# A change to a kernel

A Trainium2 kernel in raw Bass for eight cores. Each change is traced through the code before it is run; then its result is given, and at the end why.

## The inputs

From the reference program:

~~~python
kernel_name = 'mk_seq_postln_d1_jaxref_r8_d8bcbc'
_drawn_inputs = setup_inputs
def setup_inputs(seed: int=0):
    np.random.seed(seed)
    _w = jnp.asarray
    def _L0_attn_setup():
        import jax, jax.numpy as jnp
        import numpy as np
        NUM_HEADS = 16
        key = jax.random.key(seed)
        ks = jax.random.split(key, 5)
        B, S, D = (2, 256, 128)
        q = jax.random.normal(ks[0], (B, S, D), dtype=jnp.float32)
        k = jax.random.normal(ks[1], (B, S, D), dtype=jnp.float32)
        v = jax.random.normal(ks[2], (B, S, D), dtype=jnp.float32)
        in_w = jax.random.normal(ks[3], (3 * D, D), dtype=jnp.float32) * 0.02
        qkv_bias = jnp.zeros((3 * D,), dtype=jnp.float32)
        out_w = jax.random.normal(ks[4], (D, D), dtype=jnp.float32) * 0.02
        out_b = jnp.zeros((D,), dtype=jnp.float32)
        return {'q': q, 'k': k, 'v': v, 'in_w': in_w, 'qkv_bias': qkv_bias, 'out_w': out_w, 'out_b': out_b}
    _L0_attn_in = _L0_attn_setup()
    def _L0_ffn_setup():
        import jax, jax.numpy as jnp
        import numpy as np
        DIM = 128
        HIDDEN = 384
        SCALE = 1.0 / 127.0
        def _dequant(w_int, dtype):
            return w_int.astype(dtype) * jnp.asarray(SCALE, dtype)
        key = jax.random.key(seed)
        k_x, k_g, k_u, k_d = jax.random.split(key, 4)
        x = jax.random.normal(k_x, (4, 256, DIM), dtype=jnp.float32)
        w_gate = jax.random.randint(k_g, (HIDDEN, DIM), -127, 128, dtype=jnp.int32)
        w_up = jax.random.randint(k_u, (HIDDEN, DIM), -127, 128, dtype=jnp.int32)
        w_down = jax.random.randint(k_d, (DIM, HIDDEN), -127, 128, dtype=jnp.int32)
        return {'x': x, 'w_gate': w_gate, 'w_up': w_up, 'w_down': w_down}
    _L0_ffn_in = _L0_ffn_setup()
    _d = {'L0_attn_q': _L0_attn_in['q'], 'L0_attn_k': _L0_attn_in['k'], 'L0_attn_v': _L0_attn_in['v'], 'L0_attn_in_w': _L0_attn_in['in_w'], 'L0_attn_qkv_bias': _L0_attn_in['qkv_bias'], 'L0_attn_out_w': _L0_attn_in['out_w'], 'L0_attn_out_b': _L0_attn_in['out_b'], 'L0_ffn_w_gate': _L0_ffn_in['w_gate'], 'L0_ffn_w_up': _L0_ffn_in['w_up'], 'L0_ffn_w_down': _L0_ffn_in['w_down']}
    _x0 = _d['L0_attn_q']
    _d['L0_attn_q'] = jax.random.normal(jax.random.fold_in(jax.random.key(seed), 1), (8, 512, 128), dtype=_x0.dtype)
    del _x0
    return _d
def setup_inputs(seed=0):
    import zlib
    import numpy as np
    out = dict(_drawn_inputs(seed))
    spreads = {'L0_attn_qkv_bias': (0.0, 0.1), 'L0_attn_out_b': (0.0, 0.1)}
    factors = {'L0_attn_in_w': 8.0}
    for name, (base, spread) in spreads.items():
        noise = np.random.default_rng([zlib.crc32(name.encode()), seed]).standard_normal(out[name].shape)
        drawn = base * np.exp(spread * noise) if base else spread * noise
        out[name] = jnp.asarray(drawn.astype(out[name].dtype))
    for name, factor in factors.items():
        out[name] = (out[name] * factor).astype(out[name].dtype)
    return out
~~~

## The kernel

This version passes the check below. Parts that the changes do not touch are left out, as marked.

~~~python
from contextlib import ExitStack
import numpy as np
import concourse.bass as bass
from concourse import mybir
from concourse.bass_utils import run_bass_kernel_spmd
ALU = mybir.AluOpType
ACT = mybir.ActivationFunctionType
AX = mybir.AxisListType
F32 = mybir.dt.float32
BF16 = mybir.dt.bfloat16
I32 = mybir.dt.int32
NCORES = 8
P = 128
S = 512
D = 128
H = 16
HD = D // H
HID = 384
C = HID // P
J = 4
G = H // J
HALVES = 2
HALF = S // HALVES
NT = HALF // P
KT = S // P
UNITS = HALVES * G
TILES = NT * J
PAIRS = H // 2
SLOTS = 8
SHIFT_SLOTS = 2
WIDE_FROM = (UNITS - 2) * TILES
Q_PART, K_PART = (0, 0, 0, 1, 1, 2), (0, 1, 2, 0, 1, 0)
Q_SLOT, K_SLOT = (2, 5, 7), (2, 3, 4)
PARTS = 3
HEAD_ROWS = HD * SLOTS
SHIFT_ROWS = 2 * TILES
OROWS = 32
BANKS = 3
LEAD, GROWTH = 12, 5
DIRECT = (0,)
SPREAD_AT, FILL, WARM_STEPS = 9, 3, (1, 4)
SHIFT_AT, KEEP_SHIFT_AT, LAST_SHIFT_AT = 3, 1, 1
KEEP_AT, TURN_AT, FINISH_AT = 3, 6, 7
EPS = 1e-5
WEIGHT_SCALE = 1.0 / 127.0
SCORE_SCALE = 1.0 / float(HD) ** 0.5
TWO_ONES = float(np.uint32(0x3F803F80).view(np.float32))
WQ, WK, BIAS_Q, BIAS_K, ONES, FIRST = 0, P, 2 * P, 2 * P + 1, 2 * P + 2, 2 * P + 3
WV, WO, V_BIAS, IDENT, O_BIAS, LATER = 0, P, 2 * P, 3 * P, 4 * P, 4 * P + 1
def build_program():
    nc = bass.Bass("TRN2", target_bir_lowering=False)
    first_in = nc.dram_tensor("first_in", [P, FIRST], F32, kind="ExternalInput").ap()
    xT_in = nc.dram_tensor("xT_in", [P, S], F32, kind="ExternalInput").ap()
    later_in = nc.dram_tensor("later_in", [P, LATER], F32, kind="ExternalInput").ap()
    pick_in = nc.dram_tensor("pick_in", [P, 2, 2, PARTS, P], BF16, kind="ExternalInput").ap()
    ffn_in = nc.dram_tensor("ffn_in", [P, 3, HID], I32, kind="ExternalInput").ap()
    out = nc.dram_tensor("out", [S, D], F32, kind="ExternalOutput").ap()
    out_rows = out.rearrange("(h t p) d -> h p t d", h=HALVES, p=P)
    with ExitStack() as ctx:
        def sb(name, shape, dt=F32):
            return ctx.enter_context(nc.sbuf_tensor(name, shape, dt))
        def sem(name):
            return ctx.enter_context(nc.semaphore(name))
# ... lines 64 to 67 left out
        w_int = sb("w_int", [P, 3, HID], I32)
        w_ffn = sb("w_ffn", [P, 3, HID])
        eps = sb("eps", [P, NT])
        minus_half = sb("minus_half", [P, NT])
        q_rest, k_rest = sb("q_rest", [P, S]), sb("k_rest", [P, S])
        q_parts, k_parts = sb("q_parts", [P, SLOTS, S], BF16), sb("k_parts", [P, SLOTS, S], BF16)
# ... lines 74 to 76 left out
        primer = sb("primer", [P, 5])
        v_rows = sb("v_rows", [P, KT, P])
        v_ones = sb("v_ones", [P, G, KT, J, OROWS])
        neg_max = sb("neg_max", [P, 2, 2, TILES // 2])
        ident_bf = sb("ident_bf", [P, P], BF16)
# ... lines 82 to 85 left out
        o_raw = sb("o_raw", [P, 2, HALF])
        recip = sb("recip", [P, 2, NT, J])
        o_rows = sb("o_rows", [P, HALVES, NT, P])
        oT = sb("oT", [P, HALVES, HALF])
        xT_biased = sb("xT_biased", [P, S])
        x1, result = (sb(name, [P, HALVES, NT, P]) for name in ("x1", "result"))
        norm1, norm2 = ([sb(f"{name}{k}", [P, HALVES, NT, *width]) for name, width in
                         (("stats", (6,)), ("mean_var", (2,)), ("var_eps", ()), ("rstd", ()))] for k in (1, 2))
        x1T = sb("x1T", [P, HALVES, HALF])
        silu = sb("silu", [P, HALVES, C, HALF])
        hidden = sb("hidden", [P, HALVES, C, HALF])
        ps_a = ctx.enter_context(nc.psum_tensor("ps_a", [P, BANKS, S], F32))
        ps_b = ctx.enter_context(nc.psum_tensor("ps_b", [P, BANKS, S], F32))
        ps_o = ctx.enter_context(nc.psum_tensor("ps_o", [P, S], F32))
        ps_m = ctx.enter_context(nc.psum_tensor("ps_m", [P, S], F32))
# ... lines 101 to 115 left out
        k_filled = [sem(f"k_filled{p}") for p in range(PAIRS)]
        shift_filled = [sem(f"shift_filled{u}") for u in range(UNITS)]
        v_kept, v_filled = sem("v_kept"), sem("v_filled")
        w_scaled, x_bias_added = sem("w_scaled"), sem("x_bias_added")
        a_scored, a_reduced = sem("a_scored"), sem("a_reduced")
        max_split, shift_turned, shift_kept = sem("max_split"), sem("shift_turned"), sem("shift_kept")
        ident_made, spread_set = sem("ident_made"), sem("spread_set")
        b_scored, exp_done, pv_done = sem("b_scored"), sem("exp_done"), sem("pv_done")
        o_kept, o_turned, recip_made, o_rows_made = sem("o_kept"), sem("o_turned"), sem("recip_made"), sem("o_rows_made")
        rows_turned, rows_kept, out_made = sem("rows_turned"), sem("rows_kept"), sem("out_made")
        stats1, stats2, mv1, mv2 = sem("stats1"), sem("stats2"), sem("mv1"), sem("mv2")
        var1, var2, rstd1, rstd2 = sem("var1"), sem("var2"), sem("rstd1"), sem("rstd2")
        std1, std2 = sem("std1"), sem("std2")
        x1_made, x1T_made, x1T_kept = sem("x1_made"), sem("x1T_made"), sem("x1T_kept")
        gate_made, up_made, silu_done = sem("gate_made"), sem("up_made"), sem("silu_done")
        hidden_done, down_made = sem("hidden_done"), sem("down_made")
        result_made, stored = sem("result_made"), sem("stored")
        ident = later[:, IDENT:IDENT + P]
        y1 = ps_a[:, 0, 0:P], ps_a[:, 1, 0:P]
        y2 = (ps_a[:, 2, 0:P], ps_a[:, 2, P:2 * P]), y1
        gate_banks = ps_b[:, 0, :], ps_b[:, 1, :], ps_b[:, 2, :]
        up_banks = tuple(bank[:, HALF:2 * HALF] for bank in gate_banks), (ps_o[:, 0:HALF], ps_m[:, 0:HALF], ps_b[:, 0, HALF:2 * HALF])
        def b_bank(m):
            if m < WIDE_FROM or (m - WIDE_FROM) % (BANKS + 1) < BANKS:
                return ps_b[:, m % BANKS if m < WIDE_FROM else (m - WIDE_FROM) % (BANKS + 1), :]
            return ps_a[:, BANKS - 1, :]
        def b_bank_free(m):
            if m < WIDE_FROM + BANKS:
                return exp_done, m - BANKS + 1
            return (a_reduced, UNITS * TILES) if m == WIDE_FROM + BANKS else (exp_done, m - BANKS)
        def place(u):
            return divmod(u, G)
        def head(g, j):
            return (J * g + j) // 2, j % 2
        def scored_by(m):
            return min(UNITS * TILES, LEAD + m + min(m, GROWTH))
        block = ctx.enter_context(nc.Block())
        @block.sync
        def _(sp):
# ... lines 155 to 158 left out
            def fill_q(half, p):
                sp.dma_start(q_stack[:, half, p // 2, p % 2, :],
                             q_parts[2 * HD * p:2 * HD * (p + 1), :, HALF * half:HALF * (half + 1)]
                             ).then_inc(q_filled[half][p], 16)
            def fill_k(p):
                sp.dma_start(k_stack[:, p, :], k_parts[2 * HD * p:2 * HD * (p + 1), :, :]).then_inc(k_filled[p], 16)
            def fill_shift(u):
                half, g = place(u)
                sp.wait_ge(shift_kept, u)
                sp.dma_start(q_stack[0:P:HEAD_ROWS // 2, half, g, :, :].rearrange("c j s -> c (j s)"),
                             shift_parts[:, u % 2, :]).then_inc(shift_filled[u], 16)
# ... lines 170 to 193 left out
        def _(pe):
            pe.wait_ge(warm_set, 1)
            def keep_warm_in(bank, count):
                for _ in range(count):
                    pe.matmul(bank, warm[:, 0:P], warm[:, :], start=True, stop=True)
# ... lines 199 to 244 left out
            def score_b(m):
                u, b = divmod(m, TILES)
                (half, g), (kp, j) = place(u), divmod(b, J)
                p, hh = head(g, j)
                rows = slice(HEAD_ROWS * hh, HEAD_ROWS * (hh + 1))
                if b == 0:
                    pe.wait_ge(shift_filled[u], 2 if u in DIRECT else 16)
                if m >= BANKS:
                    pe.wait_ge(*b_bank_free(m))
                else:
                    pe.wait_ge(*((k_rested, 1), (k_rested, 2), (q_rested, 1))[m])
                for i in range(2):
# ... lines 257 to 259 left out
                last.then_inc(b_scored, 1)
            def weigh_values(u, kt):
                half, g = place(u)
                kp, i = divmod(kt, 2)
                if i == 0:
                    pe.wait_ge(exp_done, TILES * u + J * (kp + 1))
                if kt == 0:
                    pe.wait_ge(v_filled, g + 1)
                    if u == 0:
                        pe.wait_ge(q_rested, 2)
                    else:
                        pe.wait_ge(o_kept, u)
                for j in range(J):
                    last = pe.matmul(ps_o[OROWS * j:OROWS * (j + 1), 0:HALF], v_ones[:, g, kt, j, :],
                                     probs[:, u % 2, kp, j, HALF * i:HALF * (i + 1)], start=(kt == 0), stop=(kt == KT - 1))
                if i == 1:
                    last.then_inc(pv_done, 1)
            def turn_shift(u, free):
                pe.wait_ge(max_split, 2 * u + 2)
                pe.wait_ge(*free)
                if u in DIRECT:
                    for n in range(TILES // 2):
                        last = pe.matmul(ps_m[:, P * n:P * (n + 1)], max_spread[:, n, :], ident_bf[:, :],
                                         start=True, stop=True)
                else:
                    last = pe.matmul(ps_m[0:SHIFT_ROWS, 0:P], max_parts[:, u % 2, :, :, :]
                                     .rearrange("p h c n -> p (h c n)"), ident_bf[:, :], start=True, stop=True)
                last.then_inc(shift_turned, 1)
            def turn_outputs(u, free):
                pe.wait_ge(o_kept, u + 1)
                pe.wait_ge(*free)
                for t in range(NT):
                    last = pe.transpose(ps_m[:, t * P:(t + 1) * P], o_raw[:, u % 2, t * P:(t + 1) * P], ident)
                last.then_inc(o_turned, 1)
            def turn_rows(half, free):
                pe.wait_ge(o_rows_made, G * (half + 1))
                pe.wait_ge(*free)
                for t in range(NT):
                    last = pe.transpose(ps_m[:, t * P:(t + 1) * P], o_rows[:, half, t, :], ident)
                last.then_inc(rows_turned, 1)
            def residual_in(half, free):
                pe.wait_ge(x_bias_added, 1)
                pe.wait_ge(*free)
                for t in range(NT):
                    at = HALF * half + P * t
                    pe.matmul(y1[t], xT_biased[:, at:at + P], ident, start=True, stop=False)
            def project_out(half):
                pe.wait_ge(rows_kept, half + 1)
                for t in range(NT):
                    last = pe.matmul(y1[t], oT[:, half, t * P:(t + 1) * P], later[:, WO:WO + P], start=False, stop=True)
                last.then_inc(out_made, 1)
            def turn_x1(half, free):
                pe.wait_ge(x1_made, half + 1)
                pe.wait_ge(*free)
                for t in range(NT):
                    last = pe.transpose(ps_m[:, t * P:(t + 1) * P], x1[:, half, t, :], ident)
                last.then_inc(x1T_made, 1)
            def gate(half, c, free):
                pe.wait_ge(x1T_kept, half + 1)
                pe.wait_ge(w_scaled, 3)
                pe.wait_ge(*free)
                pe.matmul(gate_banks[c][:, 0:HALF], w_ffn[:, 0, c * P:(c + 1) * P], x1T[:, half, :],
                          start=True, stop=True).then_inc(gate_made, 1)
            def up(half, c, *free):
                for bank_free in free:
                    pe.wait_ge(*bank_free)
                pe.matmul(up_banks[half][c], w_ffn[:, 1, c * P:(c + 1) * P], x1T[:, half, :],
                          start=True, stop=True).then_inc(up_made, 1)
            def x1_in(half, t):
                pe.matmul(y2[half][t], ident, x1[:, half, t, :], start=True, stop=False)
            def down(half, c, t):
                pe.wait_ge(hidden_done, C * half + c + 1)
                last = pe.matmul(y2[half][t], hidden[:, half, c, t * P:(t + 1) * P],
                                 w_ffn[:, 2, c * P:(c + 1) * P], start=False, stop=(c == C - 1))
                if (c, t) == (C - 1, NT - 1):
                    last.then_inc(down_made, 1)
            for n in range(LEAD):
# ... lines 337 to 339 left out
                if n < LEAD - 1:
                    keep_warm_in(ps_b[:, BANKS - 1, :], 1 if n else 2)
                if n == SPREAD_AT:
                    pe.wait_ge(ident_made, 1)
                    turn_shift(0, (v_kept, 1))
            keep_warm_in(ps_b[:, BANKS - 1, :], FILL)
            pe.wait_ge(q_rested, 2)
            for m in range(UNITS * TILES):
                u, s = divmod(m, TILES)
                for n in range(scored_by(m), scored_by(m + 1)):
                    if WARM_STEPS[0] <= m < WARM_STEPS[1]:
                        keep_warm_in(ps_o[:, :], 1)
                    score_a(n)
                score_b(m)
                if s == 0 and u >= 1:
                    for kt in (0, 1):
                        weigh_values(u - 1, kt)
                if (u, s) == (G + 2, 1):
                    residual_in(0, (a_reduced, UNITS * TILES))
                if (u, s) == (G + 2, 2):
                    project_out(0)
                if (u, s) == (UNITS - 1, 1):
                    turn_x1(0, (o_rows_made, UNITS - 2))
                if s == (SHIFT_AT if u < G + 2 else LAST_SHIFT_AT) and u + 1 < UNITS:
                    turn_shift(u + 1, (shift_filled[0], 2) if u == 0 else (shift_kept, 1) if u == 1 else (o_rows_made, u - 1))
                if s == 3 and u >= 1:
                    for kt in (2, 3):
                        weigh_values(u - 1, kt)
                if (u, s) == (G + 1, 3):
                    turn_rows(0, (shift_kept, u + 1))
                if s == TURN_AT and 1 <= u < UNITS - 1:
                    turn_outputs(u - 1, (rows_kept, 1) if u == G + 1 else (shift_kept, u + 1))
            residual_in(1, (x1_made, 1))
            turn_outputs(UNITS - 2, (x1T_kept, 1))
            for kt in (0, 1):
                weigh_values(UNITS - 1, kt)
            gate(0, 0, (exp_done, UNITS * TILES - BANKS))
            for kt in (2, 3):
                weigh_values(UNITS - 1, kt)
            up(0, 0)
            gate(0, 1, (exp_done, UNITS * TILES - BANKS + 1))
            up(0, 1)
            turn_outputs(UNITS - 1, (o_rows_made, UNITS - 1))
            gate(0, 2, (exp_done, UNITS * TILES - BANKS + 2))
            up(0, 2)
            turn_rows(1, (o_rows_made, UNITS))
            pe.wait_ge(exp_done, UNITS * TILES)
            x1_in(0, 0)
            for c in range(C - 1):
                down(0, c, 0)
            project_out(1)
            down(0, C - 1, 0)
            x1_in(0, 1)
            for c in range(C):
                down(0, c, 1)
            turn_x1(1, (rows_kept, 2))
            for t in range(NT):
                x1_in(1, t)
            gate(1, 0, (hidden_done, 1))
            gate(1, 1, (hidden_done, 2))
            up(1, 0, (o_kept, UNITS))
            gate(1, 2, (hidden_done, C))
            up(1, 1, (x1T_kept, 2))
            for t in range(NT):
                down(1, 0, t)
            up(1, 2, (silu_done, C + 1))
            for c in range(1, C):
                for t in range(NT):
                    down(1, c, t)
        @block.scalar
        def _(act):
            act.dma_start(xT[:, :], xT_in).then_inc(xT_loaded, 16)
            act.wait_ge(warm_set, 1)
            act.activation(primer[:, 4:5], warm[:, 0:1], ACT.Exp)
            def first_part(made, n, dst, bank, bias, done):
                act.wait_ge(made, n + 1)
                act.activation(dst, bank[:, 0:HALF], ACT.Identity, bias=bias).then_inc(done, 1)
            def second_part(rested, n, dst, src, done):
                act.wait_ge(rested, n + 1)
                act.copy(dst, src).then_inc(done, 1)
            cols = [slice(HALF * n, HALF * (n + 1)) for n in range(2)]
            bias_q, bias_k = first[:, BIAS_Q:BIAS_Q + 1], first[:, BIAS_K:BIAS_K + 1]
            for n in range(2):
                first_part(k_made, n, k_parts[:, K_SLOT[0], cols[n]], ps_b[:, n, :], bias_k, k_first)
            first_part(q_made, 0, q_parts[:, Q_SLOT[0], cols[0]], ps_b[:, 2, :], bias_q, q_first)
            for n in range(2):
                second_part(k_rested, n, k_parts[:, K_SLOT[1], cols[n]], k_rest[:, cols[n]], k_second)
            second_part(q_rested, 0, q_parts[:, Q_SLOT[1], cols[0]], q_rest[:, cols[0]], q_second)
            first_part(q_made, 1, q_parts[:, Q_SLOT[0], cols[1]], ps_o, bias_q, q_first)
            act.wait_ge(k_picked, 1)
            act.activation(k_stack[:, 0, :], ps_a[:, 0, :], ACT.Identity, bias=first[:, ONES:ONES + 1]
                           ).then_inc(k_stacked[0], 1)
            act.wait_ge(q_picked, 1)
            act.copy(q_stack[:, 0, 0, :, :].rearrange("p j s -> p (j s)"), ps_a[:, 1, :]).then_inc(q_stacked, 1)
            act.wait_ge(v_made, 1)
            act.copy(v_rows[:, :, :].rearrange("p t n -> p (t n)"), ps_m[:, :]).then_inc(v_kept, 1)
            second_part(q_rested, 1, q_parts[:, Q_SLOT[1], cols[1]], q_rest[:, cols[1]], q_second)
            act.copy(q_parts[:, 3:5, cols[1]], q_parts[:, 2:3, cols[1]].to_broadcast([P, 2, HALF])
                     ).then_inc(q_late_repeated, 1)
            act.wait_ge(q_second, 2)
            act.copy(q_parts[:, 6, cols[1]], q_parts[:, 5, cols[1]]).then_inc(q_late_repeated, 1)
            act.wait_ge(ffn_loaded, 16)
            for w, scale in enumerate((WEIGHT_SCALE, WEIGHT_SCALE, WEIGHT_SCALE)):
                act.mul(w_ffn[:, w, :], w_int[:, w, :], scale).then_inc(w_scaled, 1)
            def exponential(m):
                u, b = divmod(m, TILES)
                kp, j = divmod(b, J)
                act.wait_ge(b_scored, m + 1)
                if u >= 2:
                    act.wait_ge(pv_done, 2 * (u - 2) + kp + 1)
                act.activation(probs[:, u % 2, kp, j, :], b_bank(m), ACT.Exp, scale=SCORE_SCALE
                               ).then_inc(exp_done, 1)
            def keep_shift_rows(u, hh):
                half, g = place(u)
                row = HEAD_ROWS * hh
                act.wait_ge(shift_turned, u + 1)
                act.copy(q_stack[row:row + SHIFT_SLOTS, half, g, :, :].rearrange("c j s -> c (j s)"),
                         ps_m[row:row + SHIFT_SLOTS, :]).then_inc(shift_filled[u], 1)
            def keep_shift(u):
                act.wait_ge(shift_turned, u + 1)
                if u >= 3:
                    act.wait_ge(shift_filled[u - 2], 16)
                act.copy(shift_parts[:, u % 2, :], ps_m[0:SHIFT_ROWS, 0:P]).then_inc(shift_kept, 1)
            def keep_outputs(u):
                act.wait_ge(pv_done, 2 * u + 2)
                if u >= 2:
                    act.wait_ge(o_turned, u - 1)
                act.copy(o_raw[:, u % 2, :], ps_o[:, 0:HALF]).then_inc(o_kept, 1)
            def keep_rows(half):
                act.wait_ge(rows_turned, half + 1)
                act.copy(oT[:, half, :], ps_m[:, 0:HALF]).then_inc(rows_kept, 1)
            def keep_x1T(half):
                act.wait_ge(x1T_made, half + 1)
                act.copy(x1T[:, half, :], ps_m[:, 0:HALF]).then_inc(x1T_kept, 1)
            def gate_silu(half, c):
                act.wait_ge(*((gate_made, C * half + c + 1) if half else (up_made, c + 1)))
                act.activation(silu[:, half, c, :], gate_banks[c][:, 0:HALF], ACT.Silu).then_inc(silu_done, 1)
            keep_shift_rows(0, 0)
            for m in range(UNITS * TILES):
                u, s = divmod(m, TILES)
                exponential(m)
                if s == KEEP_SHIFT_AT and u + 1 < UNITS:
                    keep_shift(u + 1)
                if s == KEEP_AT and u >= 1:
                    keep_outputs(u - 1)
                if (u, s) == (G + 1, 3):
                    keep_rows(0)
                if (u, s) == (UNITS - 1, 2):
                    keep_x1T(0)
            def deviation(norm, mv_done, done):
                _, mean_var, std, _ = norm
                act.wait_ge(mv_done, 2)
                act.activation(std[:, 1, :], mean_var[:, 1, :, 1], ACT.Sqrt, bias=eps[:, 0:1]).then_inc(done, 1)
            act.wait_ge(const_set, 2)
            act.activation(primer[:, 0:1], eps[:, 0:1], ACT.Silu)
            for c in range(C):
                gate_silu(0, c)
            act.activation(primer[:, 1:2], eps[:, 0:1], ACT.Sqrt)
            deviation(norm1, mv1, std1)
            act.activation(primer[:, 2:3], eps[:, 0:1], ACT.Silu)
            for c in range(C):
                gate_silu(1, c)
            act.activation(primer[:, 3:4], eps[:, 0:1], ACT.Sqrt)
            deviation(norm2, mv2, std2)
        @block.vector
        def _(dve):
            dve.memset(warm[:, :].bitcast(F32), 0.0).then_inc(warm_set, 1)
            for parts, word in ((q_parts, 0.0), (k_parts, TWO_ONES)):
                dve.memset(parts[:, 0:SHIFT_SLOTS, :].rearrange("p c s -> p (c s)").bitcast(F32), word
                           ).then_inc(slots_set, 1)
            cols = [slice(HALF * n, HALF * (n + 1)) for n in range(2)]
            bias_q, bias_k = first[:, BIAS_Q:BIAS_Q + 1], first[:, BIAS_K:BIAS_K + 1]
            def rest(part_made, n, rest_of, bank, bias, parts, done):
                dve.wait_ge(part_made, n + 1)
                dve.scalar_tensor_tensor(out=rest_of[:, cols[n]], in0=bank[:, 0:HALF], scalar=bias,
                                         in1=parts[:, 2, cols[n]], op0=ALU.add, op1=ALU.subtract).then_inc(done, 1)
            def third_part(rested, second_made, n, rest_of, second, third, done):
                dve.wait_ge(rested, n + 1)
                dve.wait_ge(second_made, n + 1)
                dve.tensor_tensor(third[:, cols[n]], rest_of[:, cols[n]], second[:, cols[n]], ALU.subtract
                                  ).then_inc(done, 1)
            def repeat(parts, to, part, columns, done):
                dve.tensor_copy(parts[:, to, columns], parts[:, part:part + 1, columns]
                                .to_broadcast(parts[:, to, columns].shape)).then_inc(done, 1)
            for n in range(2):
                rest(k_first, n, k_rest, ps_b[:, n, :], bias_k, k_parts, k_rested)
            rest(q_first, 0, q_rest, ps_b[:, 2, :], bias_q, q_parts, q_rested)
            for n in range(2):
                third_part(k_rested, k_second, n, k_rest, k_parts[:, K_SLOT[1], :], k_parts[:, K_SLOT[2], :], k_split)
            third_part(q_rested, q_second, 0, q_rest, q_parts[:, Q_SLOT[1], :], q_parts[:, Q_SLOT[2], :], q_split)
            repeat(k_parts, slice(5, 8, 2), 2, slice(0, S), k_repeated)
            repeat(k_parts, slice(6, 7), 3, slice(0, S), k_repeated)
            dve.wait_ge(k_picked, 1)
            dve.tensor_scalar(k_stack[:, 1, :], ps_a[:, 2, :], first[:, ONES:ONES + 1], None, ALU.add
                              ).then_inc(k_stacked[1], 1)
            repeat(q_parts, slice(3, 5), 2, cols[0], q_repeated)
            repeat(q_parts, slice(6, 7), 5, cols[0], q_repeated)
            def maxima(n):
                u, a = divmod(n, TILES)
                t, j = divmod(a, J)
                dve.wait_ge(a_scored, n + 1)
                at = NT * (j // 2) + t
                dve.tensor_reduce(neg_max[:, u % 2, j % 2, at:at + 1], ps_a[:, n % BANKS, :], AX.X, ALU.max,
                                  negate=True).then_inc(a_reduced, 1)
            def keep_shift_rows(u, hh):
                half, g = place(u)
                row = HEAD_ROWS * hh
                dve.wait_ge(shift_turned, u + 1)
                dve.tensor_copy(q_stack[row:row + SHIFT_SLOTS, half, g, :, :].rearrange("c j s -> c (j s)"),
                                ps_m[row:row + SHIFT_SLOTS, :]).then_inc(shift_filled[u], 1)
            def sums_inverse(u):
                dve.wait_ge(o_turned, u + 1)
                turned = ps_m[:, 0:HALF].rearrange("p (t j r) -> p t j r", t=NT, j=J)
                dve.reciprocal(recip[:, u % 2, :, :], turned[:, :, :, HD]).then_inc(recip_made, 1)
            def finish_heads(u):
                half, g = place(u)
                turned = ps_m[:, 0:HALF].rearrange("p (t j r) -> p t j r", t=NT, j=J)
                dve.wait_ge(recip_made, u + 1)
                dve.tensor_tensor(o_rows[:, half, :, J * HD * g:J * HD * (g + 1)]
                                  .rearrange("p t (j d) -> p t j d", j=J), turned[:, :, :, 0:HD],
                                  recip[:, u % 2, :, :].rearrange("p t (j o) -> p t j o", o=1)
                                  .to_broadcast([P, NT, J, HD]), ALU.mult).then_inc(o_rows_made, 1)
            def statistics(half, made, y, norm, stats_done, mv_done):
                stats, mean_var = norm[:2]
                dve.wait_ge(made, half + 1)
                for t in range(NT):
                    dve.bn_stats(stats[:, half, t, :], y[t]).then_inc(stats_done, 1)
                for t in range(NT):
                    dve.wait_ge(stats_done, NT * half + t + 1)
                    last = dve.bn_aggr(mean_var[:, half, t, :], stats[:, half, t, :])
                last.then_inc(mv_done, 1)
            def inverse(norm, var_ready, done):
                _, _, std, rstd = norm
                dve.wait_ge(var_ready, 1)
                dve.reciprocal(rstd[:, 1, :], std[:, 1, :]).then_inc(done, 1)
            def normalize(half, dst, y, norm, rstd_ready, done):
                _, mean_var, _, rstd = norm
                dve.wait_ge(rstd_ready, half + 1)
                for t in range(NT):
                    last = dve.tensor_scalar(dst[:, half, t, :], y[t], mean_var[:, half, t, 0:1],
                                             rstd[:, half, t:t + 1], ALU.subtract, ALU.mult)
                last.then_inc(done, 1)
            def keep_outputs(u):
                dve.wait_ge(pv_done, 2 * u + 2)
                dve.wait_ge(o_turned, u - 1)
                dve.tensor_copy(o_raw[:, u % 2, :], ps_o[:, 0:HALF]).then_inc(o_kept, 1)
            def keep_rows(half):
                dve.wait_ge(rows_turned, half + 1)
                dve.tensor_copy(oT[:, half, :], ps_m[:, 0:HALF]).then_inc(rows_kept, 1)
            def keep_x1T(half):
                dve.wait_ge(x1T_made, half + 1)
                dve.tensor_copy(x1T[:, half, :], ps_m[:, 0:HALF]).then_inc(x1T_kept, 1)
            def hidden_product(half, c):
                n = C * half + c
                dve.wait_ge(silu_done, n + 1)
                dve.wait_ge(up_made, n + 1)
                dve.tensor_tensor(hidden[:, half, c, :], silu[:, half, c, :], up_banks[half][c], ALU.mult
                                  ).then_inc(hidden_done, 1)
            def statistics_1(half):
                statistics(half, out_made, y1, norm1, stats1, mv1)
            def statistics_2(half):
                statistics(half, down_made, y2[half], norm2, stats2, mv2)
            for n in range(LEAD):
                maxima(n)
                if n == 0:
                    rest(q_first, 1, q_rest, ps_o, bias_q, q_parts, q_rested)
                if n == SPREAD_AT + 0:
                    keep_shift_rows(0, 1)
            for m in range(UNITS * TILES):
                u, s = divmod(m, TILES)
                for n in range(scored_by(m), scored_by(m + 1)):
                    maxima(n)
                if s == FINISH_AT and u >= 1:
                    sums_inverse(u - 1)
                    finish_heads(u - 1)
                if (u, s) == (G + 2, 0):
                    statistics_1(0)
                if (u, s) == (G + 2, 3):
                    normalize(0, x1, y1, norm1, rstd1, x1_made)
            keep_outputs(UNITS - 1)
            hidden_product(0, 0)
            sums_inverse(UNITS - 1)
            finish_heads(UNITS - 1)
            hidden_product(0, 1)
            keep_rows(1)
            hidden_product(0, 2)
            statistics_1(1)
            inverse(norm1, std1, rstd1)
            normalize(1, x1, y1, norm1, rstd1, x1_made)
            keep_x1T(1)
            statistics_2(0)
            for c in range(C):
                hidden_product(1, c)
            normalize(0, result, y2[0], norm2, rstd2, result_made)
            statistics_2(1)
            inverse(norm2, std2, rstd2)
            normalize(1, result, y2[1], norm2, rstd2, result_made)
        @block.gpsimd
        def _(pool):
            pool.memset(v_ones[:, :, :, :, :], 1.0).then_inc(ones_set, 1)
            pool.memset(minus_half[:, :], -0.5).then_inc(const_set, 1)
            pool.memset(eps[:, :], EPS).then_inc(const_set, 1)
# ... lines 642 to 650 left out
            for g in range(G):
                cols = slice(J * HD * g, J * HD * (g + 1))
                bias = later[:, V_BIAS:V_BIAS + P][:, cols].rearrange("p (o j d) -> p o j d", o=1, j=J)
                pool.tensor_tensor(v_ones[:, g, :, :, 0:HD], v_rows[:, :, cols].rearrange("p t (j d) -> p t j d", j=J),
                                   bias.to_broadcast([P, KT, J, HD]), ALU.add).then_inc(v_filled, 1)
            pool.wait_ge(xT_loaded, 16)
            pool.tensor_scalar(xT_biased[:, :], xT[:, :], later[:, O_BIAS:O_BIAS + 1], 1.0, ALU.add, ALU.mult
                               ).then_inc(x_bias_added, 1)
            def split_maxima(u):
                if u in DIRECT:
                    spread = max_spread[:, :, :].rearrange("p n (h r) -> p h n r", h=2)
                    high, low = spread[:, :, :, 0], spread[:, :, :, 1]
                else:
                    high, low = max_parts[:, u % 2, :, 0, :], max_parts[:, u % 2, :, 1, :]
                pool.wait_ge(a_reduced, TILES * (u + 1))
                if u >= 2:
                    pool.wait_ge(shift_turned, u - 1)
                pool.tensor_copy(high, neg_max[:, u % 2, :, :]).then_inc(max_split, 1)
                pool.wait_ge(max_split, 2 * u + 1)
                pool.tensor_tensor(low, neg_max[:, u % 2, :, :], high, ALU.subtract).then_inc(max_split, 1)
            def inverse_deviation(half, norm, mv_done, var_ready, ready):
                _, mean_var, var_eps, rstd = norm
                pool.wait_ge(mv_done, half + 1)
                pool.tensor_tensor(var_eps[:, half, :], mean_var[:, half, :, 1], eps[:, :], ALU.add
                                   ).then_inc(var_ready, 1)
                pool.wait_ge(var_ready, half + 1)
                pool.tensor_tensor(rstd[:, half, :], var_eps[:, half, :], minus_half[:, :], ALU.pow
                                   ).then_inc(ready, 1)
# ... lines 679 to 702 left out
        np.eye(P, dtype=np.float32), np.asarray(L0_attn_out_b)[:, None]], axis=1)
# ... lines 704 to 711 left out
~~~

## The check

Each version is built for the chip and then run in the instruction-level simulator with its race detector on. The run must end, and the outputs must be finite and agree with the reference within bounds. A version can fail by a data race, a semaphore race, a deadlock, NaN or inf, wrong values, a read of memory that it has not written, or a refusal by the build. The simulator fills memory that was never written with NaN and refuses most reads of bytes that still belong to an earlier tile.

## Change 1, to the kernel above

~~~diff
--- before.py
+++ after.py
@@ -39,7 +39,8 @@
 LEAD, GROWTH = 12, 5
 DIRECT = (0,)
 SPREAD_AT, FILL, WARM_STEPS = 9, 3, (1, 4)
-SHIFT_AT, KEEP_SHIFT_AT, LAST_SHIFT_AT = 3, 1, 1
+WARM_TAIL = 3, 2
+SHIFT_AT, KEEP_SHIFT_AT, LAST_SHIFT_AT = 2, 1, 1
 KEEP_AT, TURN_AT, FINISH_AT = 3, 6, 7
 EPS = 1e-5
 WEIGHT_SCALE = 1.0 / 127.0
@@ -126,15 +127,15 @@
         stats1, stats2, mv1, mv2 = sem("stats1"), sem("stats2"), sem("mv1"), sem("mv2")
         var1, var2, rstd1, rstd2 = sem("var1"), sem("var2"), sem("rstd1"), sem("rstd2")
         std1, std2 = sem("std1"), sem("std2")
+        last_kept = [sem(f"last_kept{t}") for t in range(NT)]
         x1_made, x1T_made, x1T_kept = sem("x1_made"), sem("x1T_made"), sem("x1T_kept")
         gate_made, up_made, silu_done = sem("gate_made"), sem("up_made"), sem("silu_done")
         hidden_done, down_made = sem("hidden_done"), sem("down_made")
         result_made, stored = sem("result_made"), sem("stored")
         ident = later[:, IDENT:IDENT + P]
         y1 = ps_a[:, 0, 0:P], ps_a[:, 1, 0:P]
-        y2 = (ps_a[:, 2, 0:P], ps_a[:, 2, P:2 * P]), y1
-        gate_banks = ps_b[:, 0, :], ps_b[:, 1, :], ps_b[:, 2, :]
-        up_banks = tuple(bank[:, HALF:2 * HALF] for bank in gate_banks), (ps_o[:, 0:HALF], ps_m[:, 0:HALF], ps_b[:, 0, HALF:2 * HALF])
+        y2 = (ps_a[:, 2, 0:P], ps_o[:, 0:P]), y1
+        ffn_banks = (ps_b[:, 0, :], ps_b[:, 1, :], ps_b[:, 2, :]), (ps_b[:, 0, :], ps_b[:, 1, :], ps_m)
         def b_bank(m):
             if m < WIDE_FROM or (m - WIDE_FROM) % (BANKS + 1) < BANKS:
                 return ps_b[:, m % BANKS if m < WIDE_FROM else (m - WIDE_FROM) % (BANKS + 1), :]
@@ -286,9 +287,12 @@
                                      .rearrange("p h c n -> p (h c n)"), ident_bf[:, :], start=True, stop=True)
                 last.then_inc(shift_turned, 1)
             def turn_outputs(u, free):
-                pe.wait_ge(o_kept, u + 1)
+                if u < UNITS - 1:
+                    pe.wait_ge(o_kept, u + 1)
                 pe.wait_ge(*free)
                 for t in range(NT):
+                    if u == UNITS - 1:
+                        pe.wait_ge(last_kept[t], 1)
                     last = pe.transpose(ps_m[:, t * P:(t + 1) * P], o_raw[:, u % 2, t * P:(t + 1) * P], ident)
                 last.then_inc(o_turned, 1)
             def turn_rows(half, free):
@@ -304,8 +308,8 @@
                     at = HALF * half + P * t
                     pe.matmul(y1[t], xT_biased[:, at:at + P], ident, start=True, stop=False)
             def project_out(half):
-                pe.wait_ge(rows_kept, half + 1)
-                for t in range(NT):
+                for t in range(NT):
+                    pe.wait_ge(rows_kept, NT * half + t + 1)
                     last = pe.matmul(y1[t], oT[:, half, t * P:(t + 1) * P], later[:, WO:WO + P], start=False, stop=True)
                 last.then_inc(out_made, 1)
             def turn_x1(half, free):
@@ -318,12 +322,12 @@
                 pe.wait_ge(x1T_kept, half + 1)
                 pe.wait_ge(w_scaled, 3)
                 pe.wait_ge(*free)
-                pe.matmul(gate_banks[c][:, 0:HALF], w_ffn[:, 0, c * P:(c + 1) * P], x1T[:, half, :],
+                pe.matmul(ffn_banks[half][c][:, 0:HALF], w_ffn[:, 0, c * P:(c + 1) * P], x1T[:, half, :],
                           start=True, stop=True).then_inc(gate_made, 1)
             def up(half, c, *free):
                 for bank_free in free:
                     pe.wait_ge(*bank_free)
-                pe.matmul(up_banks[half][c], w_ffn[:, 1, c * P:(c + 1) * P], x1T[:, half, :],
+                pe.matmul(ffn_banks[half][c][:, HALF:2 * HALF], w_ffn[:, 1, c * P:(c + 1) * P], x1T[:, half, :],
                           start=True, stop=True).then_inc(up_made, 1)
             def x1_in(half, t):
                 pe.matmul(y2[half][t], ident, x1[:, half, t, :], start=True, stop=False)
@@ -368,42 +372,39 @@
                 if (u, s) == (G + 1, 3):
                     turn_rows(0, (shift_kept, u + 1))
                 if s == TURN_AT and 1 <= u < UNITS - 1:
-                    turn_outputs(u - 1, (rows_kept, 1) if u == G + 1 else (shift_kept, u + 1))
+                    turn_outputs(u - 1, (rows_kept, NT) if u == G + 1 else (shift_kept, u + 1))
             residual_in(1, (x1_made, 1))
             turn_outputs(UNITS - 2, (x1T_kept, 1))
-            for kt in (0, 1):
+            for kt in range(KT):
                 weigh_values(UNITS - 1, kt)
             gate(0, 0, (exp_done, UNITS * TILES - BANKS))
-            for kt in (2, 3):
-                weigh_values(UNITS - 1, kt)
+            turn_outputs(UNITS - 1, (o_rows_made, UNITS - 1))
             up(0, 0)
             gate(0, 1, (exp_done, UNITS * TILES - BANKS + 1))
+            turn_rows(1, (o_rows_made, UNITS))
             up(0, 1)
-            turn_outputs(UNITS - 1, (o_rows_made, UNITS - 1))
             gate(0, 2, (exp_done, UNITS * TILES - BANKS + 2))
+            project_out(1)
             up(0, 2)
-            turn_rows(1, (o_rows_made, UNITS))
             pe.wait_ge(exp_done, UNITS * TILES)
-            x1_in(0, 0)
+            for t in range(NT):
+                x1_in(0, t)
             for c in range(C - 1):
-                down(0, c, 0)
-            project_out(1)
-            down(0, C - 1, 0)
-            x1_in(0, 1)
-            for c in range(C):
-                down(0, c, 1)
-            turn_x1(1, (rows_kept, 2))
+                for t in range(NT):
+                    down(0, c, t)
+            keep_warm_in(ps_m[:, :], WARM_TAIL[0])
+            turn_x1(1, (rows_kept, 2 * NT))
             for t in range(NT):
                 x1_in(1, t)
+            keep_warm_in(ps_b[:, 0, :], WARM_TAIL[1])
             gate(1, 0, (hidden_done, 1))
             gate(1, 1, (hidden_done, 2))
-            up(1, 0, (o_kept, UNITS))
-            gate(1, 2, (hidden_done, C))
-            up(1, 1, (x1T_kept, 2))
+            gate(1, 2, (rows_turned, 2))
+            for c in range(C):
+                up(1, c, (silu_done, C + c + 1))
             for t in range(NT):
-                down(1, 0, t)
-            up(1, 2, (silu_done, C + 1))
-            for c in range(1, C):
+                down(0, C - 1, t)
+            for c in range(C):
                 for t in range(NT):
                     down(1, c, t)
         @block.scalar
@@ -467,13 +468,13 @@
                 act.copy(o_raw[:, u % 2, :], ps_o[:, 0:HALF]).then_inc(o_kept, 1)
             def keep_rows(half):
                 act.wait_ge(rows_turned, half + 1)
-                act.copy(oT[:, half, :], ps_m[:, 0:HALF]).then_inc(rows_kept, 1)
+                act.copy(oT[:, half, :], ps_m[:, 0:HALF]).then_inc(rows_kept, NT)
             def keep_x1T(half):
                 act.wait_ge(x1T_made, half + 1)
                 act.copy(x1T[:, half, :], ps_m[:, 0:HALF]).then_inc(x1T_kept, 1)
             def gate_silu(half, c):
                 act.wait_ge(*((gate_made, C * half + c + 1) if half else (up_made, c + 1)))
-                act.activation(silu[:, half, c, :], gate_banks[c][:, 0:HALF], ACT.Silu).then_inc(silu_done, 1)
+                act.activation(silu[:, half, c, :], ffn_banks[half][c][:, 0:HALF], ACT.Silu).then_inc(silu_done, 1)
             keep_shift_rows(0, 0)
             for m in range(UNITS * TILES):
                 u, s = divmod(m, TILES)
@@ -492,11 +493,12 @@
                 act.activation(std[:, 1, :], mean_var[:, 1, :, 1], ACT.Sqrt, bias=eps[:, 0:1]).then_inc(done, 1)
             act.wait_ge(const_set, 2)
             act.activation(primer[:, 0:1], eps[:, 0:1], ACT.Silu)
-            for c in range(C):
-                gate_silu(0, c)
+            gate_silu(0, 0)
+            gate_silu(0, 1)
             act.activation(primer[:, 1:2], eps[:, 0:1], ACT.Sqrt)
             deviation(norm1, mv1, std1)
             act.activation(primer[:, 2:3], eps[:, 0:1], ACT.Silu)
+            gate_silu(0, 2)
             for c in range(C):
                 gate_silu(1, c)
             act.activation(primer[:, 3:4], eps[:, 0:1], ACT.Sqrt)
@@ -579,13 +581,15 @@
                     last = dve.tensor_scalar(dst[:, half, t, :], y[t], mean_var[:, half, t, 0:1],
                                              rstd[:, half, t:t + 1], ALU.subtract, ALU.mult)
                 last.then_inc(done, 1)
-            def keep_outputs(u):
-                dve.wait_ge(pv_done, 2 * u + 2)
-                dve.wait_ge(o_turned, u - 1)
-                dve.tensor_copy(o_raw[:, u % 2, :], ps_o[:, 0:HALF]).then_inc(o_kept, 1)
-            def keep_rows(half):
+            def keep_last(t):
+                dve.wait_ge(pv_done, 2 * UNITS)
+                dve.wait_ge(o_turned, UNITS - 2)
+                cols = slice(t * P, (t + 1) * P)
+                dve.tensor_copy(o_raw[:, (UNITS - 1) % 2, cols], ps_o[:, cols]).then_inc(last_kept[t], 1)
+            def keep_rows(half, t):
                 dve.wait_ge(rows_turned, half + 1)
-                dve.tensor_copy(oT[:, half, :], ps_m[:, 0:HALF]).then_inc(rows_kept, 1)
+                cols = slice(t * P, (t + 1) * P)
+                dve.tensor_copy(oT[:, half, cols], ps_m[:, cols]).then_inc(rows_kept, 1)
             def keep_x1T(half):
                 dve.wait_ge(x1T_made, half + 1)
                 dve.tensor_copy(x1T[:, half, :], ps_m[:, 0:HALF]).then_inc(x1T_kept, 1)
@@ -593,7 +597,7 @@
                 n = C * half + c
                 dve.wait_ge(silu_done, n + 1)
                 dve.wait_ge(up_made, n + 1)
-                dve.tensor_tensor(hidden[:, half, c, :], silu[:, half, c, :], up_banks[half][c], ALU.mult
+                dve.tensor_tensor(hidden[:, half, c, :], silu[:, half, c, :], ffn_banks[half][c][:, HALF:2 * HALF], ALU.mult
                                   ).then_inc(hidden_done, 1)
             def statistics_1(half):
                 statistics(half, out_made, y1, norm1, stats1, mv1)
@@ -616,20 +620,23 @@
                     statistics_1(0)
                 if (u, s) == (G + 2, 3):
                     normalize(0, x1, y1, norm1, rstd1, x1_made)
-            keep_outputs(UNITS - 1)
-            hidden_product(0, 0)
+            for t in range(NT):
+                keep_last(t)
             sums_inverse(UNITS - 1)
             finish_heads(UNITS - 1)
+            hidden_product(0, 0)
+            for t in range(NT):
+                keep_rows(1, t)
             hidden_product(0, 1)
-            keep_rows(1)
-            hidden_product(0, 2)
             statistics_1(1)
             inverse(norm1, std1, rstd1)
             normalize(1, x1, y1, norm1, rstd1, x1_made)
             keep_x1T(1)
+            hidden_product(0, 2)
+            hidden_product(1, 0)
+            hidden_product(1, 1)
             statistics_2(0)
-            for c in range(C):
-                hidden_product(1, c)
+            hidden_product(1, 2)
             normalize(0, result, y2[0], norm2, rstd2, result_made)
             statistics_2(1)
             inverse(norm2, std2, rstd2)
~~~

### Trace

1. The diff, in order.
 - Constants: `WARM_TAIL = 3, 2`; `SHIFT_AT` goes from 3 to 2.
 - Semaphores: `last_kept[0..1]` added.
 - Banks: `y2[0]` moves to ps_a bank 2 and ps_o cols 0:128. `ffn_banks` puts gate in cols 0:256 and up in cols 256:512 of one bank; half 1, c=2 uses ps_m.
 - PE helpers: `turn_outputs(7)` waits `last_kept[t]`; `project_out` waits `rows_kept` NT*half+t+1; gate and up use `ffn_banks`.
 - PE loop and tail: `(rows_kept, NT)`; tail reordered, with warm matmuls into ps_m and ps_b bank 0.
 - ACT: `keep_rows` increments by NT; `gate_silu(0, 2)` moves after the first deviation.
 - DVE: `keep_last(t)`, `keep_rows(half, t)`, new tail order.

2. `SHIFT_AT` 2: can PE ask for maxima it has not yet scored? Sizes are UNITS 8, TILES 8, 64 tiles. `turn_shift(1)` at m=2 needs `max_split` 4, hence `a_reduced` 16; PE has scored `scored_by(3)` = 18. At m=10 it needs 24 and has 28; at m=42 it needs 56 and has 59. ACT blocks in `keep_shift(u+1)` after exponential 8u+1. PE must pass `score_b(8u+2)`, which waits `exp_done` 8u, already given. For m=2 the wait is `q_rested` 1. There is no cycle in the printed lines (`score_a` is partly left out, and its code is unchanged).

3. ps_m around the earlier shift.
 - `turn_shift(1)` waits `shift_filled[0]` 2, both row copies.
 - `turn_shift(2)` at m=10 waits `shift_kept` 1.
 - `turn_shift(3)` at m=18 waits `o_rows_made` 1, `finish_heads(0)` at DVE m=15, fed by `turn_outputs(0)` at PE m=14.
 - `turn_shift(6)` at m=42 waits `o_rows_made` 4; `turn_rows(0)` at m=43 then waits `shift_kept` 6.
 Every overwrite follows its readers.

4. `rows_kept`: do the two producers mix? ACT gives 2 in one increment after its whole copy, so `project_out(0)` waits 1 and 2 are both met by complete data. `turn_outputs(4, (rows_kept, NT))` waits 2. DVE's increments reach 3 and 4, and each waits `rows_turned` 2, which PE issues after `project_out(0)` saw 2. The order of the three increments is therefore fixed. The Trainium skill's overview lists compute semaphores as incrementing by 1. That leaves a question about `then_inc(rows_kept, NT)`. DMA increments carry an amount in the same call, but no printed line shows an engine instruction with 2, so some build risk remains.

5. Last value unit. `weigh_values(7, 0)` waits `exp_done` 60 and `o_kept` 7, and kt=2 waits 64; `pv_done` ends at 16. `keep_last` waits 16 (2*UNITS) and `o_turned` 6. Unit 5 was the prior user of o_raw slot 1, and count 6 means it has been turned. PE reads cols 0:128 after `last_kept[0]`, while DVE copies cols 128:256: disjoint SBUF bytes, and ps_o and ps_m are different banks. `o_kept` now stops at 7; the wait for 8 in `up(1, 0)` was removed, and `turn_outputs(7)` skips its own. ps_m is free by `o_rows_made` 7.

6. Tail chain to x1, run by hand. PE: gate(0,0), turn_outputs(7), up(0,0), gate(0,1), turn_rows(1) waiting `o_rows_made` 8. DVE: keep_last twice, sums_inverse(7) on `o_turned` 8, finish_heads(7) giving 8, hidden_product(0,0) on `silu_done` 1 and `up_made` 1. ACT's first silu needs `up_made` 1, already issued before turn_rows. DVE keep_rows then gives 3 and 4, so `project_out(1)` goes on, and `out_made` is 2. PE never waits for hidden data before this point.

7. Does moving `gate_silu(0, 2)` after `deviation(norm1, mv1, std1)` close a cycle? The deviation needs `mv1` 2, from statistics_1(1), which needs `out_made` 2. DVE first runs hidden_product(0,1), needing silu 2, which ACT gives before the deviation. PE's down(0,0) and down(0,1) need `hidden_done` 1 and 2 only. So x1 is made (`x1_made` 2), PE turns it, and DVE keeps x1T before hidden_product(0,2). ACT supplies silu 3 once `up_made` is 3, from before the downs. The cycle does not exist.

8. New ps_o use. `x1_in(0, 1)` writes ps_o cols 0:128 with start. The last readers of ps_o are ACT keep_outputs(6) (`o_kept` 7 waited) and the two keep_last copies (both `last_kept` waited in turn_outputs(7)). ps_a bank 2 was read by exponential 63, and PE waits `exp_done` 64. Does some start clear these groups before `down(0, 2, t)`? The Trainium skill's PSUM page says a first matmul clears bits over its own 2 KiB bank only. Between them starts go to ps_m, ps_a banks 0 and 1, and ps_b banks 0 and 1, so both partial sums survive. `down_made` becomes 1 after the c=2, t=1 matmul; both open groups end there.

9. Warm matmuls. Into ps_m: turn_rows(1) was read by both keep_rows, and PE saw `rows_kept` 4 in project_out(1). Into ps_b bank 0: hidden_product(0,0) read the up half after silu 1, and PE saw `hidden_done` 1 in down(0,0). Both use 512 columns, as the printed `keep_warm_in(ps_o[:, :], 1)` does. `x1_in(1, t)` into y1 follows `x1_made` 2, after DVE normalised from y1.

10. Half 1. gate(1,0) waits `x1T_kept` 2 and `hidden_done` 1; gate(1,1) waits 2. gate(1,2) writes ps_m: `rows_turned` 2 is PE's own count, weak alone, but the `x1T_kept` 2 wait inside gate covers DVE's read of ps_m. Each up writes a bank that ACT reads for silu: up(1,c) waits `silu_done` 4, 5, 6, so the bank is quiet. ACT's waits are `gate_made` 4, 5, 6, all issued before any up. DVE reads the up half after `up_made` 4, 5, 6. No two engines meet in a bank.

11. Half 0 in that bank scheme: ACT waits `up_made` c+1, so silu starts after both PE writes; DVE reads after `silu_done` c+1.

12. DVE end: hidden (0,2), (1,0), (1,1), then statistics_2(0) on `down_made` 1. PE must first pass up(1,2), which waits silu 6, an ACT step with no DVE need, then down(0,2) on `hidden_done` 3, given. hidden(1,2) follows, then PE down(1,2) on 6. `hidden_done` order is still n = 0..5. normalize(0) reads ps_a bank 2 and ps_o while PE writes ps_a banks 0 and 1.

13. Operands: hidden products have one PSUM input; copies are fp32 slices. `ffn_banks[1][2]` is `ps_m` itself, indexed as `ps_m[:, 0:HALF]`, which is legal.

14. The riskiest access is gate(1,2) into ps_m, closed by `pe.wait_ge(x1T_kept, half + 1)`; next are the ps_o sums, closed by `last_kept`. No fault is found. The increment by 2 and the left-out lines are the remaining doubt, so a pass is expected.

Verdict before the run: it passes the check (chance of passing: 88 in 100).

### Result

The version passed the check.

## Why change 1 passed

A near version failed with a data race:

~~~text
PsumBankConflict: PSUM bank conflict (core 0): PE WRITE(ps_b) and the earlier DVE READ(ps_b) both use PSUM bank 5, partitions 0-31, and nothing orders them: the earlier instruction is DVE instruction #117 and engine PE is only synchronized with DVE instructions through #116.
Prior Instruction I-1337 : DVE TensorTensor out=[dt.float32@hidden_set+512:[[1536, 128], [1, 256]]] in=[dt.float32@silu_set+512:[[1536, 128], [1, 256]], dt.float32@ps_b_set+1280:[[1536, 128], [1, 256]]] op=AluOpType.mult  update:S[hidden_done]++1
[cut]
~~~

From that version to this one (the hunks that bear on the fault; 2 others are left out):

~~~diff
--- before.py
+++ after.py
@@ -136,7 +136,5 @@
         y1 = ps_a[:, 0, 0:P], ps_a[:, 1, 0:P]
         y2 = (ps_a[:, 2, 0:P], ps_o[:, 0:P]), y1
-        gate_banks = ps_b[:, 0, :], ps_b[:, 1, :], ps_b[:, 2, :]
-        up_banks = (tuple(bank[:, HALF:2 * HALF] for bank in gate_banks),
-                    (ps_m[:, 0:HALF], ps_b[:, 0, HALF:2 * HALF], ps_b[:, 1, HALF:2 * HALF]))
+        ffn_banks = (ps_b[:, 0, :], ps_b[:, 1, :], ps_b[:, 2, :]), (ps_b[:, 0, :], ps_b[:, 1, :], ps_m)
         def b_bank(m):
             if m < WIDE_FROM or (m - WIDE_FROM) % (BANKS + 1) < BANKS:
@@ -325,10 +323,10 @@
                 pe.wait_ge(w_scaled, 3)
                 pe.wait_ge(*free)
-                pe.matmul(gate_banks[c][:, 0:HALF], w_ffn[:, 0, c * P:(c + 1) * P], x1T[:, half, :],
+                pe.matmul(ffn_banks[half][c][:, 0:HALF], w_ffn[:, 0, c * P:(c + 1) * P], x1T[:, half, :],
                           start=True, stop=True).then_inc(gate_made, 1)
             def up(half, c, *free):
                 for bank_free in free:
                     pe.wait_ge(*bank_free)
-                pe.matmul(up_banks[half][c], w_ffn[:, 1, c * P:(c + 1) * P], x1T[:, half, :],
+                pe.matmul(ffn_banks[half][c][:, HALF:2 * HALF], w_ffn[:, 1, c * P:(c + 1) * P], x1T[:, half, :],
                           start=True, stop=True).then_inc(up_made, 1)
             def x1_in(half, t):
@@ -402,10 +400,9 @@
             gate(1, 0, (hidden_done, 1))
             gate(1, 1, (hidden_done, 2))
-            up(1, 0)
-            gate(1, 2, (silu_done, C))
-            up(1, 1, (silu_done, C + 1))
+            gate(1, 2, (rows_turned, 2))
+            for c in range(C):
+                up(1, c, (silu_done, C + c + 1))
             for t in range(NT):
                 down(0, C - 1, t)
-            up(1, 2, (silu_done, C + 2))
             for c in range(C):
                 for t in range(NT):
~~~

The place that could most easily have broken is `gate(1, 2, (rows_turned, 2))`. PE issues it while `hidden_product(0, 2)` may still be reading the up half of ps_b bank 2. What keeps it right is `ffn_banks`, whose last entry for half 1 is `ps_m`: PE no longer writes ps_b bank 2 after `up(0, 2)`. For ps_m itself, `pe.wait_ge(x1T_kept, half + 1)` waits for 2, after DVE's copy out of that bank.

The near version used `gate_banks[c]` for both halves, with `gate(1, 2, (silu_done, C))`. `silu_done` 3 shows only that ACT has read the gate half. DVE's read of the up half counts in `hidden_done`, and `keep_x1T(1)` comes before `hidden_product(0, 2)` on DVE, so `x1T_kept` 2 does not cover it.

The message's offsets fit: hidden offset 512 is half 0, c=2, and ps_b offset 1280 is bank 2 plus 256, which is PSUM bank 5 after ps_a's three. The PE instruction is not printed, but `gate(1, 2)` is the only later PE write there. Instruction #116 is likely the `keep_x1T(1)` copy.

The rule, from the PSUM skill page and the message, is that two engines on one bank and quadrant need an order even at disjoint columns.

The trace in hindsight. The forecast was right. Step 10 decided it, by closing `gate(1,2)` into ps_m with the `x1T_kept` 2 wait; step 14 rightly ranks that access as riskiest. Neither step says that keeping it in ps_b bank 2 would have raced with `hidden_product(0, 2)`.

Step 2 is false where it says "at m=42 it needs 56 and has 59": `scored_by(43)` is 12 + 43 + 5 = 60. The conclusion stands.

The pass settles step 4's doubt for the checker: an ACT copy may increment `rows_kept` by NT, that is 2. Step 2 is also wrong to call `score_a` partly left out: its whole definition lies in the left-out lines, and only its call is printed. The diff does not touch it. No run on a chip is shown.

To carry over. When matmul groups of the next half reuse PSUM banks whose two column halves are read by different engines, check that the wait before each write covers both readers, or that the write goes to a bank already drained.
